# A change to a kernel

A Trainium2 kernel in raw Bass. Each change is traced through the code before it is run; then its result is given, and at the end why.

## The inputs

From the reference program:

~~~python
kernel_name = 'mk_conv_attn_hybrid_d2_conv_nchw384_r4_d7ed9b'
~~~

The reference program's inputs, by name, type and shape:

~~~text
x: float32 [16, 96, 16, 16]
L0_conv_w_i2s: float32 [192, 96, 1, 3]
L0_conv_w_s2s: float32 [192, 48, 1, 3]
L0_conv_w_skip: float32 [96, 48, 1, 1]
L0_conv_b_skip: float32 [96]
L1_attn_Wq: float32 [6, 96, 16]
L1_attn_Wk: float32 [6, 96, 16]
L1_attn_Wv: float32 [6, 96, 16]
L1_attn_Wp: float32 [96, 96]
L1_attn_bp: float32 [96]
L1_ffn_gate_w: float32 [96, 4]
L1_ffn_gate_b: float32 [4]
L1_ffn_w1: float32 [4, 96, 384]
L1_ffn_b1: float32 [4, 384]
L1_ffn_w2: float32 [4, 384, 96]
L1_ffn_b2: float32 [4, 96]
~~~

## The kernel

This version passes the check below. Parts that the changes do not touch are left out, as marked.

~~~python
from contextlib import ExitStack
import concourse.bass as bass
from concourse import mybir
F32 = mybir.dt.float32
F32R = mybir.dt.float32r
BF16 = mybir.dt.bfloat16
ALU = mybir.AluOpType
ACT = mybir.ActivationFunctionType
AX = mybir.AxisListType
B, C, ROWS, W = 16, 96, 16, 16
FEAT = 48
PADW = W + 1
HPADW = W + 2
GATE_M = 64 + FEAT
HALF = B // 2
HC = HALF * W
HEADS, HS = 6, 16
VW = 32
VB = 3 * VW + HS
TT = 128
SPB = 4
BT = SPB * TT
NBLK = B * ROWS * W // BT
STEPS = 2 * ROWS
E, HID = 4, 384
NCH = E * HID // 128
CPE = HID // 128
SCALE = float(C) ** -0.5
GATE_STEPS = 14
HG = (3, 2)
UNITS = [(a, t, h) for a in range(2) for t in range(2) for h in range(0, HEADS, HG[t])]
NU = len(UNITS)
TILE_END = [1 + max(u for u, (a, t, _) in enumerate(UNITS) if 2 * a + t == s) for s in range(SPB)]
FILL = [16, 3, 3, 2, 3, 3, 2, 2, 2, 0]
TAIL = SPB * NCH - sum(FILL)
TAIL_EARLY = min(TAIL, 9)
PT_ON_ACT = (1, 2, 4, 6, 8, 9)
VALUES_AT = {2: (0, 1), 5: (2, 3, 4), 7: (5, 6), 9: (7, 8), NU: (9,)}
NPT = 5
EARLY_T0, EARLY_XT = 1, 4
def hybrid_kernel(nc, x, w_input, w_state, b_skip, wq, wk, wv, wp, bp,
                  gate_w, gate_b, w1, b1, w2, b2, ident, ident_bf, causal_bf, lower, out):
    with ExitStack() as ctx:
        def sb(name, shape, dt=F32):
            return ctx.enter_context(nc.sbuf_tensor(name, shape, dt))
        def bank(name):
            return ctx.enter_context(nc.psum_tensor(name, [128, 512], F32))
        def sem(name):
            return ctx.enter_context(nc.semaphore(name))
        id_sb = sb("id_sb", [128, 128])
        idb_sb = sb("idb_sb", [128, 128], BF16)
        causal_sb = sb("causal_sb", [128, HG[0], 128], BF16)
        lower_sb = sb("lower_sb", [128, E * E])
        win_sb = sb("win_sb", [C, 6, GATE_M])
        wi_sb = win_sb[:, 0:4].rearrange("p (t c) m -> p t c m", t=2)
        wim_sb = win_sb[:, 4:6]
        wst_sb = sb("wst_sb", [GATE_M, 4 * GATE_M + 2 * C])
        wsa_sb = wst_sb[:, 0:2 * GATE_M].rearrange("p (c m) -> p c m", c=2)
        wsb_sb = wst_sb[:, 2 * GATE_M:4 * GATE_M].rearrange("p (c m) -> p c m", c=2)
        wsk_sb = wst_sb[:, 4 * GATE_M:4 * GATE_M + C]
        wskm_sb = wst_sb[:, 4 * GATE_M + C:]
        LOW, UP = slice(0, FEAT), slice(64, GATE_M)
        bsk_sb = sb("bsk_sb", [C, 1])
        wraw = sb("wraw", [C, 2 * C + 128])
# ... lines 65 to 79 left out
        ones2 = sb("ones2", [128, 128], F32R)
        nhalf = sb("nhalf", [128, SPB])
        x_pad = sb("x_pad", [C, ROWS * B * PADW])
        h_pad = sb("h_pad", [GATE_M, B, HPADW])
        gate = sb("gate", [GATE_M, 2, 2, HC])
        fc = sb("fc", [GATE_M, 2, HC])
        ig = sb("ig", [GATE_M, 2, HC])
        cell = sb("cell", [GATE_M, 2, HC])
        tc_sb = sb("tc_sb", [GATE_M, 2, HC])
        t_cm = sb("t_cm", [C, NBLK * BT])
        t_st = sb("t_st", [C, BT])
        t0 = sb("t0", [128, SPB, C])
# ... lines 92 to 138 left out
        M = bank("M")
        A = bank("A")
        S = [bank("S0"), bank("S1")]
        T = bank("T")
        F = [bank("F0"), bank("F1"), bank("F2")]
        G = F + [A]
        L1 = [F[0], A, F[1], F[2]]
        L2 = [F[0], F[2], F[1], F[2]]
        K = [M, T]
        def last_chunk(bank):
            return max(c for c in range(NCH) if L1[c % 4] is bank)
        gates_ready = sem("gates_ready")
        skip_ready = sem("skip_ready")
# ... lines 152 to 165 left out
        cell_tanh = sem("cell_tanh")
# ... lines 167 to 174 left out
        route_exp = sem("route_exp")
        gelu_done = sem("gelu_done")
        cell_dve = sem("cell_dve")
        h_ready = sem("h_ready")
        t_half = sem("t_half")
        ln1_stats = sem("ln1_stats")
        ln1_aggr = sem("ln1_aggr")
# ... lines 182 to 201 left out
        w_input_in = sem("w_input_in")
        w_rec_in = sem("w_rec_in")
        x_in = [sem(f"x_in{i}") for i in range(4)]
# ... lines 205 to 212 left out
        zeroed = sem("zeroed")
        w_dve = sem("w_dve")
        w_act = sem("w_act")
        W_REC, W_QK, W_ALL = 2, 3, 8
        N_WIN = 14
        N_ZEROED = 7
        N_WREC = 6
        block = ctx.enter_context(nc.Block())
        def x_row(r0):
            return x_pad[:, bass.ds(r0 * (B * PADW), B * PADW)].rearrange("p (b w) -> p b w", w=PADW)
        KBD = 6 * 16
        TRI = 3 * HS
        def out_parts(slot):
            return [divmod(i, NCH) for i in range(sum(FILL[:slot]), sum(FILL[:slot + 1]))]
        def wait_alone(eng, semaphore, value):
            if not isinstance(value, int):
                value = eng.snap(eng.to_reg(value))
            eng.wait_ge(zeroed, N_ZEROED)
            eng.wait_ge(semaphore, value)
        def skip_out(row, hb):
            return t_cm[:].rearrange("p (b t) -> p b t", t=ROWS * W)[:, hb * HALF:(hb + 1) * HALF, bass.ds(row * W, W)]
        SWAPS = ((0, slice(FEAT, GATE_M), 0), (1, slice(0, 64), 1))
        CROSS = ((0, slice(0, FEAT), 1, slice(64, GATE_M)), (1, slice(64, GATE_M), 0, slice(0, FEAT)))
        def as_f32(ap):
            return ap.bitcast(F32)
        def queries_taken(eng, n, g):
            if isinstance(n, int) and n == 0:
                eng.wait_ge(q_in_first[g], 32)
            else:
                eng.wait_ge(q_in[g], 32 * n)
        def keys_taken(eng, n, a, g):
            if (a, g) != (0, 1):
                eng.wait_ge(kbd_in[a][g], KBD * (n + 1))
            elif isinstance(n, int) and n == 0:
                eng.wait_ge(kbd_in_first, KBD)
            else:
                eng.wait_ge(kbd_in[a][g], KBD * n)
        def load_queries(eng, g, taken, parts=(0, 1)):
            for part in parts:
                eng.dma_start(as_f32(q_st[part * TRI:(part + 1) * TRI, g, :]),
                              as_f32(q_cur[g * TRI:(g + 1) * TRI, part, :])).then_inc(taken[g], 16)
        def load_keys(eng, a, g, n=None):
            taken = kbd_in_first if n is not None and (a, g) == (0, 1) else kbd_in[a][g]
            cols = slice(a * 2 * TT, (a + 1) * 2 * TT)
            if n is not None:
                wait_alone(eng, khi_done, n + 1)
            for below in ((True, False) if n is not None else (False, True)):
                if n is not None and not below:
                    wait_alone(eng, klo_done, n + 1)
                for i in range(3):
                    rows_h = slice((3 * g + i) * HS, (3 * g + i + 1) * HS)
                    if below:
                        dst, src = k_bd[TRI + i * HS:TRI + (i + 1) * HS, a, 0, g, i, :], k_cur[rows_h, 0, cols]
                    else:
                        dst, src = k_bd[i * HS:(i + 1) * HS, a, :, g, i, :], k_cur[rows_h, :, cols]
                    eng.dma_start(as_f32(dst), as_f32(src)).then_inc(taken, 16)
        @block.sync
        def _(sp):
            row = B * PADW
            gates_st = wst_sb[:, 0:4 * GATE_M].rearrange("p (k m) -> p k m", m=GATE_M)
            gates_in = w_state[:, 0:4 * GATE_M].rearrange("p (k m) -> p k m", m=GATE_M)
            for blk, cols, blk_from in SWAPS:
                sp.dma_start(win_sb[:, blk::2, cols], w_input[:, blk_from::2, cols]).then_inc(w_input_in, 16)
            for i, (r0, r1) in enumerate(((0, 2), (2, 4), (4, 10), (10, ROWS))):
                sp.dma_start(x_pad[:, r0 * row:r1 * row], x[:, r0 * row:r1 * row]).then_inc(x_in[i], 16)
                if i == 0:
                    for blk, cols, blk_from in SWAPS:
                        sp.dma_start(gates_st[:, blk::2, cols], gates_in[:, blk_from::2, cols]).then_inc(w_rec_in, 16)
                if i == 1:
                    sp.dma_start(bsk_sb[:], b_skip).then_inc(w_rec_in, 16)
                if i == 3:
                    for dst, src in ((id_sb[:], ident), (idb_sb[:], ident_bf), (causal_sb[:], causal_bf),
                                     (lower_sb[:], lower), (wraw[:, 0:C], wq), (wraw[:, C:2 * C], wk),
                                     (wraw[:, 2 * C:], gate_w), (wv_sb[:], wv), (wp_sb[:], wp), (bp_sb[:], bp),
                                     (gb_sb[:], gate_b), (b1_sb[:], b1), (b2_sb[:], b2), (w2_sb[:], w2)):
                        sp.dma_start(dst, src).then_inc(w_in, 16)
                    sp.dma_start(w1raw, w1).then_inc(w1_in, 16)
            def stage(n):
                sp.dma_start(t_st[:], t_cm[:, bass.ds(n * BT, BT)]).then_inc(t_staged, 16)
            def store_y(n):
                wait_alone(sp, comb, 16 * n + 16)
                sp.dma_start(out[bass.ds(n, 1)].rearrange("a p s c -> p (a s) c"), y_sb[:]).then_inc(y_out, 16)
            def body(n, first=False, store=True, more=True):
                if first:
                    load_keys(sp, 0, 0, n)
                else:
                    wait_alone(sp, scores_ready, NU * n)
                    wait_alone(sp, qlo_done, n + 1)
                    load_queries(sp, 0, q_in)
                    load_queries(sp, 1, q_in)
                    wait_alone(sp, klo_done, n + 1)
                    load_keys(sp, 0, 0)
                    load_keys(sp, 0, 1)
                if store:
                    store_y(n - 2)
                load_keys(sp, 1, 0)
                load_keys(sp, 1, 1)
                if more:
                    wait_alone(sp, tt_ready, n + 2)
                    stage(n + 2)
            sp.wait_ge(zeroed, N_ZEROED)
            sp.wait_ge(t_half, STEPS)
            stage(1)
            body(0, first=True, store=False)
            body(1, store=False)
            with sp.Fori(2, NBLK - 2) as n:
                body(n)
            for n in range(NBLK - 2, NBLK):
                body(n, more=False)
            store_y(NBLK - 2)
            for s0, s1 in ((0, SPB - 1), (SPB - 1, SPB)):
                sp.wait_ge(comb, 16 * (NBLK - 1) + 4 * s1)
                sp.dma_start(out[NBLK - 1, :, s0:s1], y_sb[:, s0:s1]).then_inc(y_out, 16)
            sp.wait_ge(y_out, 16 * (NBLK + 1))
        @block.gpsimd
        def _(pool):
            nc.gpsimd.memset(h_pad[:], 0.0).then_inc(zeroed, 1)
            nc.gpsimd.memset(cell[:], 0.0).then_inc(zeroed, 1)
            nc.gpsimd.memset(as_f32(k_bd[:]), 0.0).then_inc(zeroed, 1)
            nc.gpsimd.memset(v_cur[:], 0.0).then_inc(zeroed, 1)
            nc.gpsimd.memset(nhalf[:], -0.5).then_inc(zeroed, 1)
            nc.gpsimd.memset(as_f32(ones2[:]), 0.0).then_inc(zeroed, 1)
            nc.gpsimd.memset(as_f32(b2hl[:]), 0.0).then_inc(zeroed, 1)
            pool.wait_ge(zeroed, N_ZEROED)
            def rstd1(n):
                wait_alone(pool, ln1_aggr, 4 * n + 4)
                nc.gpsimd.tensor_scalar(ve1[:], mv1[:, :, 1], 1e-5, None, ALU.add).then_inc(rs1_step, 1)
                pool.wait_ge(rs1_step, 2 * n + 1)
                nc.gpsimd.tensor_tensor(rs1[:], ve1[:], nhalf[:], ALU.pow).then_inc(rs1_step, 1)
            def rstd2(n, s):
                wait_alone(pool, ln2_aggr, 4 * n + s + 1)
                nc.gpsimd.tensor_scalar(ve2[:, s:s + 1], mv2[:, s, 1:2], 1e-5, None, ALU.add).then_inc(rs2_step, 1)
                pool.wait_ge(rs2_step, 8 * n + 2 * s + 1)
                nc.gpsimd.tensor_tensor(rs2[:, s:s + 1], ve2[:, s:s + 1], nhalf[:, 0:1], ALU.pow).then_inc(rs2_step, 1)
            def residual(n):
                pool.wait_ge(t0_done, n + 1)
                nc.gpsimd.tensor_tensor(tb[:], t0[:], bp_sb[:].unsqueeze(1).to_broadcast((128, SPB, C)),
                                        ALU.add).then_inc(tb_done, 1)
            def scale(n, u):
                wait_alone(pool, rden_done, NU * n + u + 1)
                _, t, _ = UNITS[u]
                nk = TT * (t + 1)
                for i in range(HG[t]):
                    p = p_sb[:, u % 3, i * nk:(i + 1) * nk]
                    last = nc.gpsimd.tensor_scalar(p, p, rden[:, u % 3, i:i + 1], 1.0, ALU.mult, ALU.mult)
                last.then_inc(scaled, 1)
            def x1_whole(n):
                wait_alone(pool, x1lo_done, n + 1)
                nc.gpsimd.tensor_tensor(x1f[:], as_f32(x1hi[:]), as_f32(x1lo[:]), ALU.add).then_inc(x1f_done, 1)
            def keep_t1(n, first):
                wait_alone(pool, t1_done, 4 * n + 4)
                if not first:
                    wait_alone(pool, comb, 16 * n)
                nc.gpsimd.tensor_copy(t1p[:], t1[:]).then_inc(t1p_done, 1)
            def body(n, first=False, last=False):
                scale(n, 0)
# ... lines 369 to 378 left out
                if not last:
                    residual(n + 1)
                    x1_whole(n + 1)
            pool.wait_ge(w_in, 16 * N_WIN)
            rstd1(0)
            x1_whole(0)
# ... lines 385 to 389 left out
            body(NBLK - 1, last=True)
        def take_pt(eng, n, u, first=False):
            t = UNITS[u][1]
            w = HG[t] * (t + 1) * TT
            eng.wait_ge(pt_ready, NU * n + u + 1)
            if u >= NPT or not first:
                eng.wait_ge(av_ready, NU * n + u - NPT + 1)
            copy = nc.scalar.copy if u in PT_ON_ACT else nc.vector.tensor_copy
            copy(pt_sb[:, u % NPT, 0:w], T[:, 0:w]).then_inc(pt_done, 1)
        @block.scalar
        def _(act):
            gates_st = wst_sb[:, 0:4 * GATE_M].rearrange("p (k m) -> p k m", m=GATE_M)
            gates_in = w_state[:, 0:4 * GATE_M].rearrange("p (k m) -> p k m", m=GATE_M)
            for blk, cols, blk_from, cols_from in CROSS:
                act.dma_start(win_sb[:, blk::2, cols], w_input[:, blk_from::2, cols_from]).then_inc(w_input_in, 16)
            for blk, cols, blk_from, cols_from in CROSS:
                act.dma_start(gates_st[:, blk::2, cols], gates_in[:, blk_from::2, cols_from]).then_inc(w_rec_in, 16)
            act.dma_start(wst_sb[:, 4 * GATE_M:], w_state[:, 4 * GATE_M:]).then_inc(w_rec_in, 16)
            def cell_gates(m, hb, src):
                act.wait_ge(gates_ready, m + 1)
                nc.scalar.activation(gate[:, hb], src[0:GATE_M, 0:2 * HC].rearrange("p (c n) -> p c n", c=2), ACT.Sigmoid
                                     ).then_inc(gates_done, 1)
            def cell_out(m, hb):
                act.wait_ge(cell_dve, 3 * m + 3)
                nc.scalar.activation(tc_sb[UP, hb], cell[UP, hb], ACT.Tanh).then_inc(cell_tanh, 1)
            for q in range(4):
                cell_gates(q, q % 2, G[q])
                cell_out(q, q % 2)
            with act.Fori(1, ROWS // 2) as it:
                for q in range(4):
                    cell_gates(4 * it + q, q % 2, G[q])
                    cell_out(4 * it + q, q % 2)
            act.wait_ge(w_in, 16 * N_WIN)
            nc.scalar.copy(whi[:], wraw[:]).then_inc(w_act, 1)
            def take_t0(n, first=False):
                act.wait_ge(tt_ready, n + 1)
                if not first:
                    act.wait_ge(tb_done, n)
                nc.scalar.copy(t0[:], M[:, 0:SPB * C].rearrange("p (s c) -> p s c", s=SPB)).then_inc(t0_done, 1)
            def take_x1(n):
                act.wait_ge(xt_ready, n + 1)
                nc.scalar.copy(x1hi[:], M[0:C, :]).then_inc(x1hi_done, 1)
            def take_q(n):
                act.wait_ge(q_ready, n + 1)
                nc.scalar.mul(q_cur[:, 0, :], S[0][0:C, :], SCALE).then_inc(qhi_done, 1)
            def take_k(n):
                act.wait_ge(k_ready, n + 1)
                nc.scalar.copy(k_cur[:, 0, :], S[1][0:C, :]).then_inc(khi_done, 1)
            def take_v(n):
                act.wait_ge(v_ready, n + 1)
                nc.scalar.copy(v_cur[:, :, :, 0:3 * VW].rearrange("p s b (u w) -> p s b u w", w=VW)[..., 0:HS],
                               M[:, 0:SPB * C].rearrange("p (s b u d) -> p s b u d", s=SPB, b=2, u=3)
                               ).then_inc(v_done, 1)
            def exps(n, u, first=False):
                act.wait_ge(max_done, NU * n + u + 1)
                if u >= 3 or not first:
                    act.wait_ge(pt_ready, NU * n + u - 2)
                _, t, _ = UNITS[u]
                nk = TT * (t + 1)
                for i in range(HG[t]):
                    last = nc.scalar.activation(p_sb[:, u % 3, i * nk:(i + 1) * nk], S[u % 2][:, i * nk:(i + 1) * nk],
                                                ACT.Exp, bias=nmax[:, u % 3, i:i + 1],
                                                accum_out=den[:, u % 3, i:i + 1])
                last.then_inc(exp_done, 1)
            def heads_out(n, s, first=False):
                act.wait_ge(av_ready, NU * n + TILE_END[s])
                if s or not first:
                    act.wait_ge(proj_ready, 4 * n + s)
                nc.scalar.copy(o_t[:], A[0:C, 0:TT]).then_inc(ot_done, 1)
            def body(n, first=False, last=False):
                if not first:
# ... lines 461 to 486 left out
                act.wait_ge(x2t_ready, n + 1)
                nc.scalar.copy(x2hi[:], T[0:C, :]).then_inc(x2hi_done, 1)
                if not first:
                    act.wait_ge(y_ready, 4 * n)
# ... lines 491 to 502 left out
            for g in range(2):
                load_queries(act, g, q_in_first, parts=(1,))
            nc.scalar.copy(b2t[:], b2_sb[:]).then_inc(w_act, 1)
            act.wait_ge(w1_in, 16)
            nc.scalar.copy(w1hi[:], w1raw).then_inc(w_act, 1)
            body(0, first=True)
            with act.Fori(1, NBLK - 1) as n:
# ... lines 510 to 514 left out
        def _(dve):
            V = nc.vector
            steps = [0]
            def setup_step(ins):
                steps[0] += 1
                ins.then_inc(w_dve, 1)
            dve.wait_ge(w_input_in, 16 * 4)
            setup_step(V.tensor_tensor(wi_sb[:, 1], wi_sb[:, 1], wim_sb[:], ALU.mult))
            dve.wait_ge(w_rec_in, 16 * N_WREC)
            setup_step(V.tensor_tensor(wsk_sb[:], wsk_sb[:], wskm_sb[:], ALU.mult))
            dve.wait_ge(zeroed, 2)
            def split_qk_weights():
                dve.wait_ge(w_act, 1)
                setup_step(V.tensor_tensor(wlo[:], wraw[:], as_f32(whi[:]), ALU.subtract))
            def split_expert_weights():
                dve.wait_ge(zeroed, N_ZEROED)
                setup_step(V.memset(as_f32(ones2[0:2]), 1.0))
                dve.wait_ge(w_act, 2)
                setup_step(V.tensor_tensor(b2l[:], b2_sb[:], as_f32(b2t[:]), ALU.subtract))
                setup_step(V.tensor_scalar(b2p[:], as_f32(b2t[:]), id_sb[0:2, 0:1], None, ALU.mult))
                dve.wait_ge(w_act, 3)
                setup_step(V.tensor_tensor(w1lo[:], w1raw, as_f32(w1hi[:]), ALU.subtract))
                dve.wait_ge(w_dve, W_ALL - 1)
                setup_step(V.scalar_tensor_tensor(b2hl[0:2], b2l[:], id_sb[0:2, 1:2], b2p[:], ALU.mult, ALU.add))
                assert steps[0] == W_ALL
            def new_cell(m, hb):
                dve.wait_ge(gates_done, m + 1)
                V.tensor_tensor(ig[UP, hb], gate[LOW, hb, 0], gate[LOW, hb, 1], ALU.mult).then_inc(cell_dve, 1)
                V.tensor_tensor(fc[UP, hb], gate[UP, hb, 0], cell[UP, hb], ALU.mult).then_inc(cell_dve, 1)
                dve.wait_ge(cell_dve, 3 * m + 2)
                V.tensor_tensor(cell[UP, hb], fc[UP, hb], ig[UP, hb], ALU.add).then_inc(cell_dve, 1)
            def new_h(m, hb, first=False):
                dve.wait_ge(cell_tanh, m + 1)
                if not first:
                    dve.wait_ge(skip_ready, m - 1)
                o = gate[UP, hb, 1].rearrange("p (b w) -> p b w", w=W)
                t = tc_sb[UP, hb].rearrange("p (b w) -> p b w", w=W)
                bs = slice(hb * HALF, (hb + 1) * HALF)
                V.tensor_tensor(h_pad[LOW, bs, 1:1 + W], o, t, ALU.mult).then_inc(h_ready, 1)
                V.tensor_tensor(h_pad[UP, bs, 0:W], o, t, ALU.mult).then_inc(h_ready, 1)
            def add_skip(m, hb, row):
                dve.wait_ge(skip_ready, m + 1)
                V.scalar_tensor_tensor(skip_out(row, hb), K[hb][0:C, 0:HC].rearrange("p (b w) -> p b w", w=W),
                                       bsk_sb[:, 0:1], x_row(row)[:, hb * HALF:(hb + 1) * HALF, 1:], ALU.add, ALU.add
                                       ).then_inc(t_half, 1)
            dve.wait_ge(x_in[0], 16)
            for m in range(2):
                new_cell(m, m)
                new_h(m, m, first=True)
            for hb in range(2):
                new_cell(2 + hb, hb)
                add_skip(hb, hb, 0)
                new_h(2 + hb, hb)
            for i in (1, 2, 3):
                dve.wait_ge(x_in[i], 16)
            with dve.Fori(2, ROWS) as row:
                for hb in range(2):
                    new_cell(2 * row + hb, hb)
                    add_skip(2 * row - 2 + hb, hb, row - 1)
                    new_h(2 * row + hb, hb)
            for hb in range(2):
                add_skip(STEPS - 2 + hb, hb, ROWS - 1)
            split_qk_weights()
            def norm1(n):
                dve.wait_ge(t0_done, n + 1)
                for s in range(SPB):
                    V.bn_stats(st1[:, s], t0[:, s]).then_inc(ln1_stats, 1)
                wait_alone(dve, ln1_stats, 4 * n + 4)
                for s in range(SPB):
                    V.bn_aggr(mv1[:, s], st1[:, s]).then_inc(ln1_aggr, 1)
            def normalize1(n):
                dve.wait_ge(rs1_step, 2 * n + 2)
                for s in range(SPB):
                    V.tensor_scalar(xh[:, s], t0[:, s], mv1[:, s, 0:1], rs1[:, s:s + 1],
                                    ALU.subtract, ALU.mult).then_inc(xh_done, 1)
            def x1_rest(n):
                dve.wait_ge(x1hi_done, n + 1)
                V.tensor_tensor(x1lo[:], M[0:C, :], as_f32(x1hi[:]), ALU.subtract).then_inc(x1lo_done, 1)
            def q_rest(n):
                dve.wait_ge(qhi_done, n + 1)
                V.scalar_tensor_tensor(q_cur[:, 1, :], S[0][0:C, :], SCALE, as_f32(q_cur[:, 0, :]), ALU.mult, ALU.subtract
                                       ).then_inc(qlo_done, 1)
            def k_rest(n):
                dve.wait_ge(khi_done, n + 1)
                V.tensor_tensor(k_cur[:, 1, :], S[1][0:C, :], as_f32(k_cur[:, 0, :]), ALU.subtract
                                ).then_inc(klo_done, 1)
            def row_max(n, u):
                _, t, _ = UNITS[u]
                nk = TT * (t + 1)
                dve.wait_ge(scores_ready, NU * n + u + 1)
                V.tensor_reduce(nmax[:, u % 3, 0:HG[t]], S[u % 2][:, 0:HG[t] * nk].rearrange("p (h k) -> p h k", k=nk),
                                AX.X, ALU.max, negate=True).then_inc(max_done, 1)
            def recip(n, u):
                dve.wait_ge(exp_done, NU * n + u + 1)
                hg = HG[UNITS[u][1]]
                V.reciprocal(rden[:, u % 3, 0:hg], den[:, u % 3, 0:hg]).then_inc(rden_done, 1)
            def attn_residual(n, s, first=False):
                dve.wait_ge(proj_ready, 4 * n + s + 1)
                dve.wait_ge(tb_done, n + 1)
                if s == 0 and not first:
                    dve.wait_ge(t1p_done, n)
                V.tensor_tensor(t1[:, s], M[:, 0:C], tb[:, s], ALU.add).then_inc(t1_done, 1)
                dve.wait_ge(t1_done, 4 * n + s + 1)
                V.bn_stats(st2[:, s], t1[:, s]).then_inc(ln2_stats, 1)
                wait_alone(dve, ln2_stats, 4 * n + s + 1)
                V.bn_aggr(mv2[:, s], st2[:, s]).then_inc(ln2_aggr, 1)
            def normalize2(n, s):
                dve.wait_ge(rs2_step, 8 * n + 2 * s + 2)
                V.tensor_scalar(xh2[:, s], t1[:, s], mv2[:, s, 0:1], rs2[:, s:s + 1],
                                ALU.subtract, ALU.mult).then_inc(xh2_done, 1)
            def route(n, part):
                base = GATE_STEPS * n
# ... lines 627 to 639 left out
                if part == 2:
                    dve.wait_ge(route_dve, base + 9)
                    V.tensor_reduce(gs2[:], gkp[:], AX.X, ALU.add).then_inc(route_dve, 1)
                    V.tensor_reduce(gs[:], ge[:], AX.X, ALU.add).then_inc(route_dve, 1)
                    dve.wait_ge(route_dve, base + 11)
                    V.scalar_tensor_tensor(gdn[:], gs[:], 1e-9, gs2[:], ALU.mult, ALU.add).then_inc(route_dve, 1)
                    dve.wait_ge(route_dve, base + 12)
                    V.reciprocal(grd[:], gdn[:]).then_inc(route_dve, 1)
# ... lines 648 to 656 left out
                V.tensor_tensor(geo[:].rearrange("p s e j -> p s (e j)"), geq[:].rearrange("p s e j -> p s (e j)"),
                                lower_sb[:].unsqueeze(1).to_broadcast((128, SPB, E * E)), ALU.mult).then_inc(route_dve, 1)
                dve.wait_ge(route_dve, base + 6)
                V.tensor_tensor(gbt[:], gtr[:], geo[:], ALU.add).then_inc(route_dve, 1)
                dve.wait_ge(route_dve, base + 7)
                V.tensor_reduce(grk[:], gbt[:], AX.X, ALU.add).then_inc(route_dve, 1)
                dve.wait_ge(route_dve, base + 8)
                V.scalar_tensor_tensor(gkp[:], grk[:], 1.5, ge[:], ALU.is_lt, ALU.mult).then_inc(route_dve, 1)
            def combine(n, s, first):
                dve.wait_ge(y_ready, 4 * n + s + 1)
                dve.wait_ge(t1p_done, n + 1)
                if s == 0 and not first:
                    dve.wait_ge(y_out, 16 * n)
                for e in range(E):
                    if e:
                        dve.wait_ge(comb, 16 * n + 4 * s + e)
                    V.scalar_tensor_tensor(y_sb[:, s], L2[s][:, e * C:(e + 1) * C], gw[:, s, e:e + 1],
                                           t1p[:, s] if e == 0 else y_sb[:, s], ALU.mult, ALU.add).then_inc(comb, 1)
            def body(n, first=False, second=False, last=False):
                if not first:
# ... lines 677 to 737 left out
        def _(pe):
            mm = nc.tensor.matmul
            def split3(dst, hi_l, lo_l, hi_r, lo_r, stop=True, **kw):
                mm(dst, hi_l, hi_r, start=True, stop=False, **kw)
                mm(dst, hi_l, lo_r, start=False, stop=False, **kw)
                return mm(dst, lo_l, hi_r, start=False, stop=stop, **kw)
            def input_part(m, q, row, ready=False, fresh=False):
                bs = slice(q % 2 * HALF, (q % 2 + 1) * HALF)
                if not fresh:
                    pe.wait_ge(gates_done, m - 3)
                xr = x_row(row)
                for c in range(2):
                    for tap in range(2):
                        last = mm(G[q][0:GATE_M, c * HC:(c + 1) * HC], wi_sb[:, tap, c], xr[:, bs, tap:tap + W],
                                  start=(c == 0 and tap == 0), stop=ready, skip_group_check=True)
                if ready:
                    last.then_inc(gates_ready, 1)
            def state_part(m, q):
                bs = slice(q % 2 * HALF, (q % 2 + 1) * HALF)
                pe.wait_ge(h_ready, 2 * m - 2)
                for c in range(2):
                    d = G[q][0:GATE_M, c * HC:(c + 1) * HC]
                    mm(d, wsa_sb[:, c], h_pad[:, bs, 0:W], start=False, stop=False, skip_group_check=True)
                    last = mm(d, wsb_sb[:, c], h_pad[:, bs, 2:2 + W], start=False, stop=True, skip_group_check=True)
                last.then_inc(gates_ready, 1)
            def skip(m, hb, fresh=False):
                bs = slice(hb * HALF, (hb + 1) * HALF)
                if not fresh:
                    pe.wait_ge(t_half, m - 1)
                mm(K[hb][0:C, 0:HC], wsk_sb[:], h_pad[:, bs, 1:1 + W], start=True, stop=True).then_inc(skip_ready, 1)
            def half_step(m, q, row, fresh=False, more=True):
                state_part(m, q)
                skip(m - 2, q % 2, fresh)
                if more:
                    input_part(m + 2, (q + 2) % 4, row + 1)
            pe.wait_ge(w_dve, 1)
            pe.wait_ge(x_in[0], 16)
            for m in range(4):
                input_part(m, m, m // 2, ready=m < 2, fresh=True)
            pe.wait_ge(w_dve, W_REC)
            pe.wait_ge(zeroed, 2)
            pe.wait_ge(x_in[1], 16)
            for m in (2, 3):
                half_step(m, m, m // 2, fresh=True)
            for i in (2, 3):
                pe.wait_ge(x_in[i], 16)
            with pe.Fori(1, ROWS // 2 - 1) as it:
                for q in range(4):
                    half_step(4 * it + q, q, 2 * it + q // 2)
            for m in range(STEPS - 4, STEPS):
                half_step(m, m % 4, m // 2, more=m < STEPS - 2)
            def keep_clock(count):
                for _ in range(count):
                    mm(F[0][:, 0:HG[0] * TT], idb_sb[:], causal_sb[:], start=True, stop=True)
            pe.wait_ge(w_in, 16 * N_WIN)
            pe.wait_ge(gates_done, STEPS - 3)
            for hb in range(2):
                keep_clock((6, 8)[hb])
                pe.wait_ge(h_ready, 2 * STEPS - 2 + 2 * hb)
                skip(STEPS - 2 + hb, hb)
            keep_clock(2)
            def tokens_first(n):
                src = t_cm if isinstance(n, int) and n == 0 else t_st
                if src is t_st:
                    pe.wait_ge(t_staged, 16 * n)
                for s in range(SPB):
                    last = nc.tensor.transpose(M[:, s * C:(s + 1) * C], src[:, s * TT:(s + 1) * TT], id_sb[0:C, 0:C])
                last.then_inc(tt_ready, 1)
            def channels_first(n):
                for s in range(SPB):
                    pe.wait_ge(xh_done, 4 * n + s + 1)
                    last = nc.tensor.transpose(M[0:C, s * TT:(s + 1) * TT], xh[:, s], id_sb[:])
                last.then_inc(xt_ready, 1)
            def project_q(n):
                pe.wait_ge(x1lo_done, n + 1)
                split3(S[0][0:C, :], whi[:, 0:C], wlo[:, 0:C], x1hi[:], x1lo[:]).then_inc(q_ready, 1)
            def project_k(n):
                split3(S[1][0:C, :], whi[:, C:2 * C], wlo[:, C:2 * C], x1hi[:], x1lo[:]).then_inc(k_ready, 1)
            def project_v(n):
                pe.wait_ge(x1f_done, n + 1)
                for s in range(SPB):
                    last = mm(M[:, s * C:(s + 1) * C], x1f[:, s * TT:(s + 1) * TT], wv_sb[:], start=True, stop=True)
                last.then_inc(v_ready, 1)
# ... lines 821 to 843 left out
            def probs_t(n, u, first=False):
                pe.wait_ge(scaled, NU * n + u + 1)
                if u:
                    pe.wait_ge(pt_done, NU * n + u)
                elif not first:
                    pe.wait_ge(x2lo_done, n)
                t = UNITS[u][1]
                for i in range(HG[t] * (t + 1)):
                    last = nc.tensor.transpose(T[:, i * TT:(i + 1) * TT], p_sb[:, u % 3, i * TT:(i + 1) * TT], id_sb[:])
                last.then_inc(pt_ready, 1)
# ... lines 854 to 872 left out
            def project_out(n, s):
                pe.wait_ge(ot_done, 4 * n + s + 1)
                mm(M[:, 0:C], o_t[:], wp_sb[:], start=True, stop=True).then_inc(proj_ready, 1)
            def expert_out(n, parts):
                for s, c in parts:
                    dst = L2[s]
                    if c == 0:
                        if s == 3:
                            pe.wait_ge(comb, 16 * n + 8)
                        else:
                            pe.wait_ge(gelu_done, NCH * n + last_chunk(dst) + 1)
                        mm(dst[:, 0:E * C], ones2[:], b2hl[:], start=True, stop=False, skip_group_check=True)
                    if s == 0:
# ... lines 886 to 906 left out
            def route_logits(n):
                for s in range(SPB):
                    ts = slice(s * TT, (s + 1) * TT)
                    last = split3(M[:, s * E:(s + 1) * E], x2hi[:, ts], x2lo[:, ts], whi[:, 2 * C:2 * C + E],
                                  wlo[:, 2 * C:2 * C + E], skip_group_check=True)
                last.then_inc(route_t_ready, 1)
# ... lines 913 to 1007 left out
def kernel(x, L0_conv_w_i2s, L0_conv_w_s2s, L0_conv_w_skip, L0_conv_b_skip, L1_attn_Wq, L1_attn_Wk, L1_attn_Wv,
# ... lines 1009 to 1015 left out
    GROUP = 3
# ... lines 1017 to 1050 left out
    a["gate_b"] = np.broadcast_to(np.tile(np.asarray(L1_ffn_gate_b), SPB), (128, SPB * E))
# ... lines 1052 to 1064 left out
    for name, v in a.items():
        v = np.ascontiguousarray(v)
        arrays[f"in_{name}"] = v
        args[name] = nc.dram_tensor(f"in_{name}", v.shape, mybir.dt.from_np(v.dtype), kind="ExternalInput").ap()
    args["out"] = nc.dram_tensor("out_y", (NBLK, 128, SPB, C), F32, kind="ExternalOutput").ap()
# ... lines 1070 to 1074 left out
~~~

## The check

Each version is built for the chip and then run in the instruction-level simulator with its race detector on. The run must end, and the outputs must be finite and agree with the reference within bounds. A version can fail by a data race, a semaphore race, a deadlock, NaN or inf, wrong values, a read of memory that it has not written, or a refusal by the build. The simulator fills memory that was never written with NaN and refuses most reads of bytes that still belong to an earlier tile.

## Change 1, to the kernel above

~~~diff
--- before.py
+++ after.py
@@ -51,14 +51,13 @@
         idb_sb = sb("idb_sb", [128, 128], BF16)
         causal_sb = sb("causal_sb", [128, HG[0], 128], BF16)
         lower_sb = sb("lower_sb", [128, E * E])
-        win_sb = sb("win_sb", [C, 6, GATE_M])
-        wi_sb = win_sb[:, 0:4].rearrange("p (t c) m -> p t c m", t=2)
-        wim_sb = win_sb[:, 4:6]
-        wst_sb = sb("wst_sb", [GATE_M, 4 * GATE_M + 2 * C])
-        wsa_sb = wst_sb[:, 0:2 * GATE_M].rearrange("p (c m) -> p c m", c=2)
-        wsb_sb = wst_sb[:, 2 * GATE_M:4 * GATE_M].rearrange("p (c m) -> p c m", c=2)
-        wsk_sb = wst_sb[:, 4 * GATE_M:4 * GATE_M + C]
-        wskm_sb = wst_sb[:, 4 * GATE_M + C:]
+        win_sb = sb("win_sb", [C, 3, 4 * FEAT])
+        wi_sb = win_sb[:, 0:2]
+        wim_sb = win_sb[:, 2]
+        wst_sb = sb("wst_sb", [GATE_M, 2, 4 * FEAT])
+        wsk2_sb = sb("wsk2_sb", [GATE_M, 2 * C])
+        wsk_sb = wsk2_sb[:, 0:C]
+        wskm_sb = wsk2_sb[:, C:]
         LOW, UP = slice(0, FEAT), slice(64, GATE_M)
         bsk_sb = sb("bsk_sb", [C, 1])
         wraw = sb("wraw", [C, 2 * C + 128])
@@ -80,12 +79,12 @@
         ones2 = sb("ones2", [128, 128], F32R)
         nhalf = sb("nhalf", [128, SPB])
         x_pad = sb("x_pad", [C, ROWS * B * PADW])
-        h_pad = sb("h_pad", [GATE_M, B, HPADW])
-        gate = sb("gate", [GATE_M, 2, 2, HC])
-        fc = sb("fc", [GATE_M, 2, HC])
-        ig = sb("ig", [GATE_M, 2, HC])
-        cell = sb("cell", [GATE_M, 2, HC])
-        tc_sb = sb("tc_sb", [GATE_M, 2, HC])
+        xw = sb("xw", [C, 4, PADW * HALF])
+        h_pad = sb("h_pad", [GATE_M, 2, HPADW * HALF])
+        gate = sb("gate", [HC, 2, 6, FEAT])
+        prod = sb("prod", [HC, 2, 2, FEAT])
+        tc_sb = sb("tc_sb", [HC, 2, FEAT])
+        h_tok = sb("h_tok", [HC, 2, FEAT])
         t_cm = sb("t_cm", [C, NBLK * BT])
         t_st = sb("t_st", [C, BT])
         t0 = sb("t0", [128, SPB, C])
@@ -175,7 +174,11 @@
         route_exp = sem("route_exp")
         gelu_done = sem("gelu_done")
         cell_dve = sem("cell_dve")
-        h_ready = sem("h_ready")
+        xw_done = sem("xw_done")
+        h_tok_done = sem("h_tok_done")
+        ht_ready = sem("ht_ready")
+        h_low = sem("h_low")
+        h_up = sem("h_up")
         t_half = sem("t_half")
         ln1_stats = sem("ln1_stats")
         ln1_aggr = sem("ln1_aggr")
@@ -214,9 +217,9 @@
         w_dve = sem("w_dve")
         w_act = sem("w_act")
         W_REC, W_QK, W_ALL = 2, 3, 8
-        N_WIN = 14
+        N_WIN = 13
         N_ZEROED = 7
-        N_WREC = 6
+        N_WREC = 7
         block = ctx.enter_context(nc.Block())
         def x_row(r0):
             return x_pad[:, bass.ds(r0 * (B * PADW), B * PADW)].rearrange("p (b w) -> p b w", w=PADW)
@@ -231,8 +234,16 @@
             eng.wait_ge(semaphore, value)
         def skip_out(row, hb):
             return t_cm[:].rearrange("p (b t) -> p b t", t=ROWS * W)[:, hb * HALF:(hb + 1) * HALF, bass.ds(row * W, W)]
-        SWAPS = ((0, slice(FEAT, GATE_M), 0), (1, slice(0, 64), 1))
-        CROSS = ((0, slice(0, FEAT), 1, slice(64, GATE_M)), (1, slice(64, GATE_M), 0, slice(0, FEAT)))
+        PLACES = ((0, 0, UP), (1, 1, UP), (2, 1, LOW), (3, 0, LOW))
+        def load_input_weights(eng, places):
+            for place, blk, cols in places:
+                eng.dma_start(win_sb[:, :, place * FEAT:(place + 1) * FEAT], w_input[:, blk::2, cols]
+                              ).then_inc(w_input_in, 16)
+        def load_state_weights(eng, places):
+            taps = w_state[:, 0:4 * GATE_M].rearrange("p (k m) -> p k m", m=GATE_M)
+            for place, blk, cols in places:
+                eng.dma_start(wst_sb[:, :, place * FEAT:(place + 1) * FEAT], taps[:, blk::2, cols]
+                              ).then_inc(w_rec_in, 16)
         def as_f32(ap):
             return ap.bitcast(F32)
         def queries_taken(eng, n, g):
@@ -269,19 +280,15 @@
         @block.sync
         def _(sp):
             row = B * PADW
-            gates_st = wst_sb[:, 0:4 * GATE_M].rearrange("p (k m) -> p k m", m=GATE_M)
-            gates_in = w_state[:, 0:4 * GATE_M].rearrange("p (k m) -> p k m", m=GATE_M)
-            for blk, cols, blk_from in SWAPS:
-                sp.dma_start(win_sb[:, blk::2, cols], w_input[:, blk_from::2, cols]).then_inc(w_input_in, 16)
+            load_input_weights(sp, PLACES[0:2])
             for i, (r0, r1) in enumerate(((0, 2), (2, 4), (4, 10), (10, ROWS))):
                 sp.dma_start(x_pad[:, r0 * row:r1 * row], x[:, r0 * row:r1 * row]).then_inc(x_in[i], 16)
                 if i == 0:
-                    for blk, cols, blk_from in SWAPS:
-                        sp.dma_start(gates_st[:, blk::2, cols], gates_in[:, blk_from::2, cols]).then_inc(w_rec_in, 16)
+                    load_state_weights(sp, PLACES[0:2])
                 if i == 1:
                     sp.dma_start(bsk_sb[:], b_skip).then_inc(w_rec_in, 16)
                 if i == 3:
-                    for dst, src in ((id_sb[:], ident), (idb_sb[:], ident_bf), (causal_sb[:], causal_bf),
+                    for dst, src in ((idb_sb[:], ident_bf), (causal_sb[:], causal_bf),
                                      (lower_sb[:], lower), (wraw[:, 0:C], wq), (wraw[:, C:2 * C], wk),
                                      (wraw[:, 2 * C:], gate_w), (wv_sb[:], wv), (wp_sb[:], wp), (bp_sb[:], bp),
                                      (gb_sb[:], gate_b), (b1_sb[:], b1), (b2_sb[:], b2), (w2_sb[:], w2)):
@@ -327,7 +334,7 @@
         @block.gpsimd
         def _(pool):
             nc.gpsimd.memset(h_pad[:], 0.0).then_inc(zeroed, 1)
-            nc.gpsimd.memset(cell[:], 0.0).then_inc(zeroed, 1)
+            nc.gpsimd.memset(gate[:, :, 2], 0.0).then_inc(zeroed, 1)
             nc.gpsimd.memset(as_f32(k_bd[:]), 0.0).then_inc(zeroed, 1)
             nc.gpsimd.memset(v_cur[:], 0.0).then_inc(zeroed, 1)
             nc.gpsimd.memset(nhalf[:], -0.5).then_inc(zeroed, 1)
@@ -398,27 +405,50 @@
             copy(pt_sb[:, u % NPT, 0:w], T[:, 0:w]).then_inc(pt_done, 1)
         @block.scalar
         def _(act):
-            gates_st = wst_sb[:, 0:4 * GATE_M].rearrange("p (k m) -> p k m", m=GATE_M)
-            gates_in = w_state[:, 0:4 * GATE_M].rearrange("p (k m) -> p k m", m=GATE_M)
-            for blk, cols, blk_from, cols_from in CROSS:
-                act.dma_start(win_sb[:, blk::2, cols], w_input[:, blk_from::2, cols_from]).then_inc(w_input_in, 16)
-            for blk, cols, blk_from, cols_from in CROSS:
-                act.dma_start(gates_st[:, blk::2, cols], gates_in[:, blk_from::2, cols_from]).then_inc(w_rec_in, 16)
-            act.dma_start(wst_sb[:, 4 * GATE_M:], w_state[:, 4 * GATE_M:]).then_inc(w_rec_in, 16)
+            load_input_weights(act, PLACES[2:4])
+            load_state_weights(act, PLACES[2:4])
+            act.dma_start(id_sb[:], ident).then_inc(w_rec_in, 16)
+            act.dma_start(wsk2_sb[:], w_state[:, 4 * GATE_M:]).then_inc(w_rec_in, 16)
             def cell_gates(m, hb, src):
                 act.wait_ge(gates_ready, m + 1)
-                nc.scalar.activation(gate[:, hb], src[0:GATE_M, 0:2 * HC].rearrange("p (c n) -> p c n", c=2), ACT.Sigmoid
+                nc.scalar.activation(gate[:, hb].rearrange("p (a b) f -> p a b f", a=2)[:, :, 0:2], src[:, 0:4 * FEAT].rearrange("p (a b f) -> p a b f", a=2, b=2), ACT.Sigmoid
                                      ).then_inc(gates_done, 1)
             def cell_out(m, hb):
-                act.wait_ge(cell_dve, 3 * m + 3)
-                nc.scalar.activation(tc_sb[UP, hb], cell[UP, hb], ACT.Tanh).then_inc(cell_tanh, 1)
+                act.wait_ge(cell_dve, 2 * m + 2)
+                nc.scalar.activation(tc_sb[:, hb], gate[:, hb, 2], ACT.Tanh).then_inc(cell_tanh, 1)
+            def take_h(m, hb):
+                act.wait_ge(ht_ready, m + 1)
+                nc.scalar.copy(h_pad[UP, hb, 0:HC], S[hb][LOW, 0:HC]).then_inc(h_up, 1)
+            def turn_x(q, row):
+                hb = q % 2
+                nc.scalar.copy(xw[:, q].rearrange("p (w b) -> p w b", b=HALF),
+                               x_row(row)[:, hb * HALF:(hb + 1) * HALF].rearrange("p b w -> p w b")
+                               ).then_inc(xw_done, 1)
+            act.wait_ge(x_in[0], 16)
+            for q in range(4):
+                turn_x(q, q // 2)
             for q in range(4):
                 cell_gates(q, q % 2, G[q])
+                if q:
+                    take_h(q - 1, (q - 1) % 2)
+                else:
+                    act.wait_ge(x_in[1], 16)
                 cell_out(q, q % 2)
-            with act.Fori(1, ROWS // 2) as it:
+                turn_x(q, 2 + q // 2)
+            for i in (2, 3):
+                act.wait_ge(x_in[i], 16)
+            with act.Fori(1, ROWS // 2 - 1) as it:
                 for q in range(4):
                     cell_gates(4 * it + q, q % 2, G[q])
+                    take_h(4 * it + q - 1, (q - 1) % 2)
                     cell_out(4 * it + q, q % 2)
+                    turn_x(q, 2 * it + 2 + q // 2)
+            for q in range(4):
+                m = STEPS - 4 + q
+                cell_gates(m, q % 2, G[q])
+                take_h(m - 1, (q - 1) % 2)
+                cell_out(m, q % 2)
+            take_h(STEPS - 1, 1)
             act.wait_ge(w_in, 16 * N_WIN)
             nc.scalar.copy(whi[:], wraw[:]).then_inc(w_act, 1)
             def take_t0(n, first=False):
@@ -537,31 +567,30 @@
                 dve.wait_ge(w_dve, W_ALL - 1)
                 setup_step(V.scalar_tensor_tensor(b2hl[0:2], b2l[:], id_sb[0:2, 1:2], b2p[:], ALU.mult, ALU.add))
                 assert steps[0] == W_ALL
+            def take_h(m, hb):
+                dve.wait_ge(ht_ready, m + 1)
+                V.tensor_copy(h_pad[LOW, hb, HALF:HALF + HC], S[hb][LOW, 0:HC]).then_inc(h_low, 1)
             def new_cell(m, hb):
                 dve.wait_ge(gates_done, m + 1)
-                V.tensor_tensor(ig[UP, hb], gate[LOW, hb, 0], gate[LOW, hb, 1], ALU.mult).then_inc(cell_dve, 1)
-                V.tensor_tensor(fc[UP, hb], gate[UP, hb, 0], cell[UP, hb], ALU.mult).then_inc(cell_dve, 1)
-                dve.wait_ge(cell_dve, 3 * m + 2)
-                V.tensor_tensor(cell[UP, hb], fc[UP, hb], ig[UP, hb], ALU.add).then_inc(cell_dve, 1)
-            def new_h(m, hb, first=False):
+                V.tensor_tensor(prod[:, hb], gate[:, hb, 0:2], gate[:, hb, 2:4], ALU.mult).then_inc(cell_dve, 1)
+                dve.wait_ge(cell_dve, 2 * m + 1)
+                V.tensor_tensor(gate[:, hb, 2], prod[:, hb, 0], prod[:, hb, 1], ALU.add).then_inc(cell_dve, 1)
+            def new_h(m, hb):
                 dve.wait_ge(cell_tanh, m + 1)
-                if not first:
-                    dve.wait_ge(skip_ready, m - 1)
-                o = gate[UP, hb, 1].rearrange("p (b w) -> p b w", w=W)
-                t = tc_sb[UP, hb].rearrange("p (b w) -> p b w", w=W)
-                bs = slice(hb * HALF, (hb + 1) * HALF)
-                V.tensor_tensor(h_pad[LOW, bs, 1:1 + W], o, t, ALU.mult).then_inc(h_ready, 1)
-                V.tensor_tensor(h_pad[UP, bs, 0:W], o, t, ALU.mult).then_inc(h_ready, 1)
+                V.tensor_tensor(h_tok[:, hb], gate[:, hb, 4], tc_sb[:, hb], ALU.mult).then_inc(h_tok_done, 1)
             def add_skip(m, hb, row):
                 dve.wait_ge(skip_ready, m + 1)
-                V.scalar_tensor_tensor(skip_out(row, hb), K[hb][0:C, 0:HC].rearrange("p (b w) -> p b w", w=W),
+                V.scalar_tensor_tensor(skip_out(row, hb), K[hb][0:C, 0:HC].rearrange("p (w b) -> p b w", b=HALF),
                                        bsk_sb[:, 0:1], x_row(row)[:, hb * HALF:(hb + 1) * HALF, 1:], ALU.add, ALU.add
                                        ).then_inc(t_half, 1)
             dve.wait_ge(x_in[0], 16)
-            for m in range(2):
-                new_cell(m, m)
-                new_h(m, m, first=True)
+            new_cell(0, 0)
+            new_h(0, 0)
+            take_h(0, 0)
+            new_cell(1, 1)
+            new_h(1, 1)
             for hb in range(2):
+                take_h(1 + hb, 1 - hb)
                 new_cell(2 + hb, hb)
                 add_skip(hb, hb, 0)
                 new_h(2 + hb, hb)
@@ -569,9 +598,11 @@
                 dve.wait_ge(x_in[i], 16)
             with dve.Fori(2, ROWS) as row:
                 for hb in range(2):
+                    take_h(2 * row + hb - 1, 1 - hb)
                     new_cell(2 * row + hb, hb)
                     add_skip(2 * row - 2 + hb, hb, row - 1)
                     new_h(2 * row + hb, hb)
+            take_h(STEPS - 1, 1)
             for hb in range(2):
                 add_skip(STEPS - 2 + hb, hb, ROWS - 1)
             split_qk_weights()
@@ -741,59 +772,61 @@
                 mm(dst, hi_l, hi_r, start=True, stop=False, **kw)
                 mm(dst, hi_l, lo_r, start=False, stop=False, **kw)
                 return mm(dst, lo_l, hi_r, start=False, stop=stop, **kw)
-            def input_part(m, q, row, ready=False, fresh=False):
-                bs = slice(q % 2 * HALF, (q % 2 + 1) * HALF)
+            def input_part(m, q, ready=False, fresh=False):
+                pe.wait_ge(xw_done, m + 1)
                 if not fresh:
                     pe.wait_ge(gates_done, m - 3)
-                xr = x_row(row)
-                for c in range(2):
-                    for tap in range(2):
-                        last = mm(G[q][0:GATE_M, c * HC:(c + 1) * HC], wi_sb[:, tap, c], xr[:, bs, tap:tap + W],
-                                  start=(c == 0 and tap == 0), stop=ready, skip_group_check=True)
+                for tap in range(2):
+                    last = mm(G[q][:, 0:4 * FEAT], xw[:, q, tap * HALF:tap * HALF + HC], wi_sb[:, tap], start=(tap == 0),
+                              stop=ready and tap == 1, skip_group_check=True)
                 if ready:
                     last.then_inc(gates_ready, 1)
             def state_part(m, q):
-                bs = slice(q % 2 * HALF, (q % 2 + 1) * HALF)
-                pe.wait_ge(h_ready, 2 * m - 2)
-                for c in range(2):
-                    d = G[q][0:GATE_M, c * HC:(c + 1) * HC]
-                    mm(d, wsa_sb[:, c], h_pad[:, bs, 0:W], start=False, stop=False, skip_group_check=True)
-                    last = mm(d, wsb_sb[:, c], h_pad[:, bs, 2:2 + W], start=False, stop=True, skip_group_check=True)
-                last.then_inc(gates_ready, 1)
+                pe.wait_ge(h_low, m - 1)
+                pe.wait_ge(h_up, m - 1)
+                d = G[q][:, 0:4 * FEAT]
+                mm(d, h_pad[:, q % 2, 0:HC], wst_sb[:, 0], start=False, stop=False, skip_group_check=True)
+                mm(d, h_pad[:, q % 2, 2 * HALF:2 * HALF + HC], wst_sb[:, 1], start=False, stop=True, skip_group_check=True
+                   ).then_inc(gates_ready, 1)
+            def turn_h(m, hb):
+                pe.wait_ge(h_tok_done, m + 1)
+                nc.tensor.transpose(S[hb][LOW, 0:HC], h_tok[:, hb], id_sb[:]).then_inc(ht_ready, 1)
             def skip(m, hb, fresh=False):
-                bs = slice(hb * HALF, (hb + 1) * HALF)
                 if not fresh:
                     pe.wait_ge(t_half, m - 1)
-                mm(K[hb][0:C, 0:HC], wsk_sb[:], h_pad[:, bs, 1:1 + W], start=True, stop=True).then_inc(skip_ready, 1)
-            def half_step(m, q, row, fresh=False, more=True):
+                mm(K[hb][0:C, 0:HC], wsk_sb[:], h_pad[:, hb, HALF:HALF + HC], start=True, stop=True
+                   ).then_inc(skip_ready, 1)
+            def half_step(m, q, fresh=False, more=True):
                 state_part(m, q)
+                turn_h(m - 1, 1 - q % 2)
                 skip(m - 2, q % 2, fresh)
                 if more:
-                    input_part(m + 2, (q + 2) % 4, row + 1)
+                    input_part(m + 2, (q + 2) % 4)
             pe.wait_ge(w_dve, 1)
-            pe.wait_ge(x_in[0], 16)
             for m in range(4):
-                input_part(m, m, m // 2, ready=m < 2, fresh=True)
+                input_part(m, m, ready=m < 2, fresh=True)
             pe.wait_ge(w_dve, W_REC)
             pe.wait_ge(zeroed, 2)
-            pe.wait_ge(x_in[1], 16)
+            turn_h(0, 0)
             for m in (2, 3):
-                half_step(m, m, m // 2, fresh=True)
-            for i in (2, 3):
-                pe.wait_ge(x_in[i], 16)
+                half_step(m, m, fresh=True)
             with pe.Fori(1, ROWS // 2 - 1) as it:
                 for q in range(4):
-                    half_step(4 * it + q, q, 2 * it + q // 2)
+                    half_step(4 * it + q, q)
             for m in range(STEPS - 4, STEPS):
-                half_step(m, m % 4, m // 2, more=m < STEPS - 2)
+                half_step(m, m % 4, more=m < STEPS - 2)
             def keep_clock(count):
                 for _ in range(count):
                     mm(F[0][:, 0:HG[0] * TT], idb_sb[:], causal_sb[:], start=True, stop=True)
             pe.wait_ge(w_in, 16 * N_WIN)
             pe.wait_ge(gates_done, STEPS - 3)
             for hb in range(2):
-                keep_clock((6, 8)[hb])
-                pe.wait_ge(h_ready, 2 * STEPS - 2 + 2 * hb)
+                keep_clock((4, 6)[hb])
+                if hb:
+                    turn_h(STEPS - 1, 1)
+                    keep_clock(3)
+                pe.wait_ge(h_low, STEPS - 1 + hb)
+                pe.wait_ge(h_up, STEPS - 1 + hb)
                 skip(STEPS - 2 + hb, hb)
             keep_clock(2)
             def tokens_first(n):
~~~

### Trace

1. Hunks in order.
- Weights: `win_sb` becomes [96,3,192], `wst_sb` [112,2,192], and `wsk2_sb` is new.
- State: `xw` [96,4,136], `h_pad` [112,2,144], `gate` [128,2,6,48], `prod`, `tc_sb`, `h_tok`. `cell`, `fc` and `ig` go.
- Semaphores: `h_ready` goes; `xw_done`, `h_tok_done`, `ht_ready`, `h_low`, `h_up` come.
- Constants: `N_WIN` 13, `N_WREC` 7.
- Loads: `PLACES` with two helpers; `id_sb` moves to the scalar queue.
- Pool: the second memset is now `gate[:, :, 2]`.
- Scalar: four-slot sigmoid, tanh of slot 2, `take_h`, `turn_x`.
- Vector: `take_h`, two-step `new_cell`, `new_h` into `h_tok`, and `add_skip` with a new view of `K[hb]`.
- Tensor: activations stationary, `turn_h` into `S[hb]`, changed waits and clock-keeping.

2. DMA counts. The `w_in` list loses `ident`: 13 remain. `w_rec_in` gets 2 + 1 on sync and 2 + 1 + 1 on scalar, which is 7. `w_input_in` gets 2 + 2, and the vector engine waits for 16 * 4. `id_sb` is covered by the `w_rec_in` wait, then `w_dve` 2, before `turn_h(0, 0)`. All three agree.

3. Do gate places match the old layout? Formerly c=0 UP was (block 0, UP), c=0 LOW was (1, UP), c=1 LOW was (1, LOW) and c=1 UP was (0, LOW). `PLACES` puts (0,UP), (1,UP), (1,LOW), (0,LOW) in places 0 to 3. With `(a b)`, b=3, the sigmoid writes slots 0, 1, 3, 4. `prod = gate[0:2] * gate[2:4]` gives forget times cell and the input pair, and slot 4 is the output gate. `blk::2` of six input blocks yields tap 0, tap 1 and mask, matching `wi_sb` and `wim_sb`. The mapping holds.

4. Matmul shapes. `xw[:, q, tap*8 : tap*8+128]` is [96,128] stationary and `wi_sb[:, tap]` is [96,192] moving; the output is [128,192], 768 bytes of one bank. The state matmul contracts 112 rows. One `start=True` at tap 0 covers all partitions, and the remaining matmuls accumulate into that bank. The transpose takes [128,48] to [48,128]. Legal.

5. First trips of the new chain. PE issues inputs 0 to 3 after `xw_done` 1 to 4. ACT does gates 0, waits for `x_in[1]`, does tanh after `cell_dve` 2, then `turn_x(0, 2)` makes `xw_done` 5. DVE raises `h_tok_done` 1, `turn_h(0)` raises `ht_ready` 1, and both `take_h` copies follow. `half_step(2)` needs `h_low` and `h_up` 1, then `turn_h(1)` needs `h_tok_done` 2. `input_part(4)` needs `xw_done` 5 and `gates_done` 1. No cycle appears.

6. Middle and last trips. For it=3, q=1, m=13: `gates_ready` 14 comes from `state_part(13)`, which waits for 12 copies; ACT then takes h 12 and turns row 8 for m=17. Last `turn_x` is at it=6, q=3: row 15 and count 4+4+24 = 32. DVE takes h 0, 1, 2, then 3 to 30, then 31; ACT takes the same 32. The tail turns h 31 after `h_tok_done` 32 and runs skip 31 after both copies reach 32. The counts close.

7. Reuse hazards.
- `xw[:, q]` for m+4 is rewritten after `gates_ready` m+1, which follows input m; the Trainium skill's TensorE page says matmuls complete in program order.
- `h_pad[hb]` is rewritten after `ht_ready` m+1, issued after `state_part(m)` and `skip(m-2)`.
- `S[hb]` is rewritten after both earlier copies, through the `h_low` and `h_up` waits.
- `gate`, `tc_sb` and `h_tok` are protected through the same chain.
- Slot 2 starts at zero, behind `dve.wait_ge(zeroed, 2)`.

8. Could the two `take_h` copies collide? Both wait only for `ht_ready` m+1 and read `S[hb][LOW, 0:HC]` from ScalarE and VectorE. The Trainium skill's PSUM page says two such reads in one bank and quadrant at once raise a collision on the chip. Nothing orders them. Both are reads, so the bytes conflict in no ordinary sense; whether the check's detector counts this pair is not shown. It remains a possible fault.

9. Padding layout. `h_pad` is now (w b) with 8 entries per w. LOW is written from 8 to 135 and UP from 0 to 127; reads at 0, 8 and 16 correspond to old offsets 0, 1 and 2 in w. The untouched margins were zeroed. Correct.

10. Does the skip result return to the right tokens? `skip` uses `h_pad[:, hb, HALF:HALF + HC]`, so column j of `K[hb]` is w = j // 8, b = j % 8. `add_skip` reads it as `rearrange("p (w b) -> p w b", b=HALF)`: shape [96,16,8], streamed with w outer. Its output `skip_out` is [96,8,16], b outer and w inner, and `x_row(row)[:, ..., 1:]` is also [96,8,16].

11. By hand: output element 1 is b=0, w=1, and the x operand agrees. K's element 1 is column 1, which is w=0, b=1. Output element 16 is b=1, w=0; K's element 16 is column 16, w=2, b=0. Only positions with matching flattened order agree. In `turn_x` the other side is permuted with `"p b w -> p w b"`; here nothing is. All operands have 128 elements per partition, so a stream of that length exists, but hidden states are added to other images and columns.

12. Does anything later undo this? `t_cm` feeds `tokens_first` directly and, through `t_st`, the later blocks. Its order is (b, row, w), and x within it is correct, so no single later permutation could repair the sum. Every row and both halves are affected. The values stay finite. The unequal shapes [96,16,8] and [96,8,16] might also be refused by the builder, but no printed line or Trainium skill page states such a check for this instruction.

13. Ranking: the permuted `K[hb]` operand corrupts every skip on every schedule. The concurrent PSUM reads are only possible as a detected fault, and a shape refusal rests on an unseen check. The forecast is that the run ends with finite outputs that disagree with the reference.

Verdict before the run: it gives wrong values (chance of passing: 4 in 100).

### Result

The version failed with a data race.

~~~text
PsumBankConflict: PSUM bank conflict (core 0): Activation READ(S0) and the earlier DVE READ(S0) both use PSUM bank 2, partitions 0-31, and nothing orders them: the earlier instruction is DVE instruction #6 and engine Activation is only synchronized with DVE instructions through #5.
Prior Instruction I-1271 : DVE TensorCopy wait:S[ht_ready]>=1 out=[dt.float32@h_pad_set+8:[[288, 48], [1, 128]]] in=[dt.float32@S0_set:[[512, 48], [1, 128]]]  update:S[h_low]++1
Current Instruction I-678 : ACT TensorCopy wait:S[ht_ready]>=1 out=[dt.float32@h_pad_set+18432:[[288, 48], [1, 128]]] in=[dt.float32@S0_set:[[512, 48], [1, 128]]]  update:S[h_up]++1
~~~

## Trying a fix

Step 8 found it: I-1271 is VectorE's `h_low` copy and I-678 ScalarE's `h_up` copy. Both wait only for `ht_ready` 1 and read `S0`, bank 2. ScalarE's comes later in its chain, so it must wait for the other copy.

~~~diff
--- before.py
+++ after.py
@@ -418,5 +418,5 @@
                 nc.scalar.activation(tc_sb[:, hb], gate[:, hb, 2], ACT.Tanh).then_inc(cell_tanh, 1)
             def take_h(m, hb):
-                act.wait_ge(ht_ready, m + 1)
+                act.wait_ge(h_low, m + 1)
                 nc.scalar.copy(h_pad[UP, hb, 0:HC], S[hb][LOW, 0:HC]).then_inc(h_up, 1)
             def turn_x(q, row):
~~~

`h_low` m+1 rises after VectorE's copy, which itself follows the transpose, so ScalarE inherits both orders. No cycle arises: that copy precedes `new_cell(m + 1)`, and the next `h_low` increment needs a transpose issued after `h_up` m+1. The risk is the separate fault of steps 10 to 12, the `K[hb]` order in `add_skip`, which this patch leaves and which would give wrong values once the conflict is gone. Chance of passing: 42 in 100.

The patched version passed the check.

The run confirms the added order; the patched version was not run on a chip. It cures the fault: the two copies can no longer overlap. The cause's "must wait" is too strong: VectorE could wait for `h_up` in its `take_h` instead. The forecast's second fault is false: `add_skip` reads `"p (w b) -> p b w"`, which matches its partners, and the check passed with that line untouched.

## Why change 1 failed

The deciding rule is in the message and in the Trainium skill's PSUM page: two engines may not use one bank and quadrant unordered, reads included. That page measured error 1004 and wrong data from colliding reads, so a chip is exposed whenever the copies overlap. Before the change, VectorE alone wrote both parts of `h_pad` in `new_h`, from `gate` and `tc_sb` in SBUF, so those writes read no PSUM.

The trace in hindsight. Step 8 named the true pair but closed it as only possible, saying the bytes "conflict in no ordinary sense". The check's rule for a bank conflict needs overlap of bank and quadrant with no order, and the step had already shown both. That made the fault certain.

The permutation fault claimed in steps 10 to 12 is false, and the forecast before the run rested on it; the shapes and orders those steps give for `skip_out`, `x_row` and `t_cm` are right. The line is `rearrange("p (w b) -> p b w", b=HALF)`: its result is p, b, w, shape [96,8,16], matching `skip_out` and `x_row`. Element 1 is b=0, w=1, which is K column 8, the correct one. Step 10 gave the shape [96,16,8] without reading the right-hand side of the pattern. The possible refusal over unequal shapes in step 12 falls with it.

Step 13 therefore ranked an invented fault above the real one.

To carry over. When two engines use one PSUM bank and 32-partition quadrant, check that something orders them, even where both only read. Read the output side of a `rearrange` pattern before forming its shape.
